# A change to a kernel

A Trainium2 kernel in raw Bass. Each change is traced through the code before it is run; then its result is given, and at the end why.

## The inputs

From the reference program:

~~~python
kernel_name = 'mk_sandwich_d1_jaxref_r4_3895c6'
_drawn_inputs = setup_inputs
def setup_inputs(seed: int=0):
    np.random.seed(seed)
    _w = jnp.asarray
    def _L0_attn_setup():
        import jax, jax.numpy as jnp
        import numpy as np
        import math
        B, S, D = (4, 512, 256)
        H = 16
        HD = D // H
        DL = 64
        LAMBDA_DECAY = 0.01
        key = jax.random.key(seed)
        ks = jax.random.split(key, 8)
        sc = lambda fan_in: 1.0 / math.sqrt(fan_in)
        return {'x': jax.random.normal(ks[0], (B, S, D), dtype=jnp.float32), 'W_q': jax.random.normal(ks[1], (D, D), dtype=jnp.float32) * sc(D), 'W_k': jax.random.normal(ks[2], (D, D), dtype=jnp.float32) * sc(D), 'W_v': jax.random.normal(ks[3], (D, D), dtype=jnp.float32) * sc(D), 'W_o': jax.random.normal(ks[4], (D, D), dtype=jnp.float32) * sc(D), 'W_down_kv': jax.random.normal(ks[5], (D, DL), dtype=jnp.float32) * sc(D), 'W_up_k': jax.random.normal(ks[6], (DL, D), dtype=jnp.float32) * sc(DL), 'W_up_v': jax.random.normal(ks[7], (DL, D), dtype=jnp.float32) * sc(DL)}
    _L0_attn_in = _L0_attn_setup()
    def _L0_ffn_setup():
        import jax, jax.numpy as jnp
        import numpy as np
        HIDDEN = 256
        N_ROUTED = 16
        N_SHARED = 2
        TOP_K = 2
        MID_R = HIDDEN // 4
        MID_S = HIDDEN // 2
        key = jax.random.key(seed)
        ks = jax.random.split(key, 8)
        s = 0.02
        return {'x': jax.random.normal(ks[0], (2, 256, HIDDEN), dtype=jnp.float32), 'router_w': jax.random.normal(ks[1], (HIDDEN, N_ROUTED), dtype=jnp.float32) * s, 'wg_r': jax.random.normal(ks[2], (N_ROUTED, HIDDEN, MID_R), dtype=jnp.float32) * s, 'wu_r': jax.random.normal(ks[3], (N_ROUTED, HIDDEN, MID_R), dtype=jnp.float32) * s, 'wd_r': jax.random.normal(ks[4], (N_ROUTED, MID_R, HIDDEN), dtype=jnp.float32) * s, 'wg_s': jax.random.normal(ks[5], (N_SHARED, HIDDEN, MID_S), dtype=jnp.float32) * s, 'wu_s': jax.random.normal(ks[6], (N_SHARED, HIDDEN, MID_S), dtype=jnp.float32) * s, 'wd_s': jax.random.normal(ks[7], (N_SHARED, MID_S, HIDDEN), dtype=jnp.float32) * s}
    _L0_ffn_in = _L0_ffn_setup()
    _d = {'L0_attn_x': _L0_attn_in['x'], 'L0_attn_W_q': _L0_attn_in['W_q'], 'L0_attn_W_k': _L0_attn_in['W_k'], 'L0_attn_W_v': _L0_attn_in['W_v'], 'L0_attn_W_o': _L0_attn_in['W_o'], 'L0_attn_W_down_kv': _L0_attn_in['W_down_kv'], 'L0_attn_W_up_k': _L0_attn_in['W_up_k'], 'L0_attn_W_up_v': _L0_attn_in['W_up_v'], 'L0_ffn_router_w': _L0_ffn_in['router_w'], 'L0_ffn_wg_r': _L0_ffn_in['wg_r'], 'L0_ffn_wu_r': _L0_ffn_in['wu_r'], 'L0_ffn_wd_r': _L0_ffn_in['wd_r'], 'L0_ffn_wg_s': _L0_ffn_in['wg_s'], 'L0_ffn_wu_s': _L0_ffn_in['wu_s'], 'L0_ffn_wd_s': _L0_ffn_in['wd_s']}
    _x0 = _d['L0_attn_x']
    _d['L0_attn_x'] = jax.random.normal(jax.random.fold_in(jax.random.key(seed), 1), (2, 2048, 256), dtype=_x0.dtype)
    del _x0
    return _d
def setup_inputs(seed=0):
    import zlib
    import numpy as np
    out = dict(_drawn_inputs(seed))
    spreads = {}
    factors = {}
    for name, (base, spread) in spreads.items():
        noise = np.random.default_rng([zlib.crc32(name.encode()), seed]).standard_normal(out[name].shape)
        drawn = base * np.exp(spread * noise) if base else spread * noise
        out[name] = jnp.asarray(drawn.astype(out[name].dtype))
    for name, factor in factors.items():
        out[name] = (out[name] * factor).astype(out[name].dtype)
    return out
~~~

## The kernel

This version passes the check below. Parts that the changes do not touch are left out, as marked.

~~~python
import numpy as np
import concourse.bass as bass
from concourse import mybir
from contextlib import ExitStack
F32 = mybir.dt.float32
U32 = mybir.dt.uint32
I32 = mybir.dt.int32
BF16 = mybir.dt.bfloat16
F32R = mybir.dt.float32r
ALU = mybir.AluOpType
ACT = mybir.ActivationFunctionType
AX = mybir.AxisListType
P = 128
B, S, D = 2, 2048, 256
T = B * S
H, HD = 16, 16
# ... lines 17 to 20 left out
KT = S // P
CH = 512
QC = S // CH
CT = CH // P
NB = T // CH
# ... lines 26 to 38 left out
NT = 48
ROWS_X = NE * S
# ... lines 41 to 43 left out
def emit(nc, io):
    ctx = ExitStack()
    with ctx:
        sb = lambda n, s, d=F32: ctx.enter_context(nc.sbuf_tensor(n, s, d))
        given = []
        def sem(n):
            given.append(nc.alloc_semaphore(n))
            return given[-1]
# ... lines 52 to 66 left out
        dram = lambda n, s: nc.dram_tensor(n, s, F32, kind="Internal").ap()
        attn_dram = dram("attn_dram", [T, D])
        halves_dram = nc.dram_tensor("halves_dram", [4, B * H, HD, 2, S], F32, kind="Internal").ap()
        xs_dram = [dram(f"xs_dram{b}", [ROWS_X, D]) for b in range(B)]
        y_dram = [dram(f"y_dram{b}", [NT * P, D]) for b in range(B)]
# ... lines 72 to 79 left out
        with nc.If(beyond == 1):
# ... lines 81 to 83 left out
            common["sem"] = lambda n: nc.alloc_semaphore("s_" + n)
# ... lines 85 to 97 left out
def store_parts(sp, parts_dram, part, rows, cols, which, done):
    for a in range(2):
        dst = parts_dram[2 * which + a].rearrange("i h d s -> i (h d) s")[:, rows, cols]
        sp.dma_start(dst.rearrange("i r s -> r i s"), part[:, which, a]).then_inc(done, 16)
def load_stack(sp, stack, parts_dram, m, par, done):
    for kind in range(4):
        src = parts_dram[kind].rearrange("i h d s -> i (h d) s")[:, bass.ds(m * HD, HD)]
        for pt, row, count in ((0, 0, 3), (1, 3, 2), (2, 5, 1)):
            parts = src[pt:pt + 1].to_broadcast([count, HD, S]) if kind < 2 else src[0:count]
            sp.dma_start(stack[row * HD:(row + count) * HD, par, kind, :], parts).then_inc(done, 16)
def store_halves(sp, halves_dram, part, rows, c, which, done):
    at = (c % 2) * (S // 2) + (c // 2) * CH if which == 0 else c * CH
    cols = slice(at, at + CH) if isinstance(at, int) else bass.ds(at, CH)
    for a in range(2):
        dst = halves_dram[2 * which + a].rearrange("h d i s -> (h d) i s")[rows, :, cols]
        sp.dma_start(dst, part[:, which, a]).then_inc(done, 16)
def load_halves(sp, K_st, Q_st, halves_dram, m, par, done):
    for a in range(2):
        keys = halves_dram[2 + a].rearrange("h d i s -> (h d) i s")[bass.ds(m * HD, HD)]
        queries = halves_dram[a].rearrange("h d i s -> (h d i) s")[bass.ds(m * 2 * HD, 2 * HD)]
        for g in range(2):
            for i in range(2):
                at = g * TILE_ROWS + 2 * HD * i
                src = keys[:, i:i + 1, :].to_broadcast([HD, 2, S])
                sp.dma_start(K_st[at:at + 2 * HD, par, a, :].bitcast(F32), src).then_inc(done, 16)
                src = queries[:, g * (S // 2):(g + 1) * (S // 2)]
                sp.dma_start(Q_st[at:at + 2 * HD, par, a, :].bitcast(F32), src).then_inc(done, 16)
def prologue(nc, io, sem, ident, xT, V_all, decay, small, w_qk, w_unit, K_st, Q_st, work, ps, halves_dram, **_):
# ... lines 126 to 136 left out
    xn = carve(work, 8192, 2, CT, D)
    bn = carve(small, 0, NB, CT, 6)
    mv = carve(small, 192, NB, CT, 2)
    ve = carve(small, 256, NB, CT)
    rs = carve(small, 288, NB, CT)
    mhalf = carve(small, 320, CT)
# ... lines 143 to 152 left out
    stats, aggr, var_eps, rstd, xn_ready = sem("stats"), sem("aggr"), sem("var_eps"), sem("rstd"), sem("xn_ready")
# ... lines 154 to 159 left out
    with nc.Block() as block:
        @block.sync
        def _(sp):
# ... lines 163 to 186 left out
            sp.wait_ge(xn_ready, NB)
# ... lines 188 to 192 left out
        def _(pool):
            nc.gpsimd.memset(mhalf, -0.5).then_inc(half_set, 1)
            pool.wait_ge(half_set, 1)
            for n in range(NB):
                pool.wait_ge(var_eps, n + 1)
                nc.gpsimd.tensor_tensor(rs[:, n], ve[:, n], mhalf, ALU.pow).then_inc(shift_c, 1)
                pool.wait_ge(shift_c, n + 1)
                nc.gpsimd.tensor_tensor(shift[:, n], neg_mean[:, n], rs[:, n], ALU.mult).then_inc(rstd, 1)
# ... lines 201 to 204 left out
        def _(dve):
# ... lines 206 to 225 left out
            nc.vector.tensor_tensor(w_kv, w_k, w_v, ALU.add).then_inc(kv_sum, 1)
            nc.vector.tensor_copy(w_qk[:, 0], w_q)
            for n in range(NB):
# ... lines 229 to 231 left out
                i.then_inc(stats, 1)
                dve.wait_ge(stats, n + 1)
# ... lines 234 to 238 left out
                nc.vector.tensor_scalar(ve[:, n], mv[:, n, :, 1], LN_EPS, None, ALU.add).then_inc(var_eps, 1)
# ... lines 240 to 250 left out
        def _(pe):
# ... lines 252 to 301 left out
        def _(act):
# ... lines 303 to 306 left out
            def normalise(n):
                act.wait_ge(rstd, n + 1)
# ... lines 309 to 326 left out
def attention(nc, sem, ident, xT, V_all, decay, small, w_qk, w_unit, K_st, Q_st, work, ps, attn_dram, halves_dram, first_block, **_):
# ... lines 328 to 333 left out
    dmask, _ = diagonal_masks(small)
# ... lines 335 to 346 left out
    wait = lambda eng, name, v: eng.wait_ge(s_[name], v + PRIME)
# ... lines 348 to 378 left out
        at = s * P % HALF
# ... lines 380 to 388 left out
    with nc.Block() as block:
        @block.sync
        def _(sp):
            def store_att(it):
                wait(sp, "att_sb", 2 * it + 2)
                dst = attn_dram.rearrange("(b t p) (u d) -> b u p t d", b=B, p=P, d=2 * HD)
                sp.dma_start(dst[bass.ds(it // (H // 2), 1), bass.ds(it % (H // 2), 1)].rearrange("b u p t d -> p (b u t) d"), att).then_inc(s_["att_out"], 16)
            def pair(it, prep, first, last):
                for par in range(2):
                    n = it * 2 + par
                    end = last and par
                    if par == 1 and prep:
                        for which in range(2):
                            wait(sp, "prep_sb", 2 * it + which + 1)
                            store_halves(sp, halves_dram, part, bass.ds((it // PPU + 1) * P, P), it % PPU, which, s_[f"out{which}"])
                    if not end:
                        wait(sp, "sc_ps", n * NHALF)
                        if not first or par:
# ... lines 407 to 409 left out
                    if par == 0 and not first:
                        store_att(it - 1)
                    if end:
                        wait(sp, "att_out", 16 * H // 2)
                        wait(sp, "w", NPAIR - PPU)
                        wait(sp, "proj_ps", PREPS)
                        wait(sp, "prep_sb", PREPS)
# ... lines 417 to 426 stand in the diff
            first_block["gpsimd_start"](pool)
            prime(pool, "vg", "w", "att_out", "stk0", "stk1", "out0", "out1")
            def values(m, par):
                nc.gpsimd.tensor_copy(Vg[:, par, :, 0:HD], V_all[:, bass.ds(m, 1)].rearrange("p o k d -> p (o k) d")).then_inc(s_["vg"], 1)
            def weights(half):
                nc.gpsimd.tensor_copy(w_unit[:, :, :, :], w_qk[:, :, :, bass.ds(half * P, P)]).then_inc(s_["w"], 1)
# ... lines 433 to 437 left out
            def pair(it, prep, first, last):
                for par in range(2):
# ... lines 440 to 443 left out
                    if not (last and par):
                        wait(pool, "pv_done", n * NSTEP)
                        values(n + 1, 1 - par)
                    else:
                        wait(pool, "prep_sb", PREPS)
                        nc.gpsimd.tensor_tensor(after_bd, bound[:, 0:1], bound[:, 1:2], ALU.mult)
                        nc.gpsimd.partition_all_reduce(bound_all, bound, P, bass.bass_isa.ReduceOp.max).then_inc(bd_all, 1)
                        first_block["first_factors"](pool, 0)
# ... lines 452 to 454 left out
        def _(dve):
# ... lines 456 to 523 left out
        def _(pe):
# ... lines 525 to 593 left out
        def _(act):
# ... lines 595 to 622 left out
def prologue_shifted(nc, io, sem, ident, xT, V_all, decay, small, w_qk, w_unit, stack, part, work, ps, parts_dram, **_):
# ... lines 624 to 634 left out
    xn = carve(work, 8192, 2, CT, D)
    bn = carve(small, 0, NB, CT, 6)
    mv = carve(small, 192, NB, CT, 2)
    ve = carve(small, 256, NB, CT)
    rs = carve(small, 288, NB, CT)
    mhalf = carve(small, 320, CT)
# ... lines 641 to 649 left out
    stats, aggr, var_eps, rstd, xn_ready = sem("stats"), sem("aggr"), sem("var_eps"), sem("rstd"), sem("xn_ready")
# ... lines 651 to 656 left out
    with nc.Block() as block:
        @block.sync
        def _(sp):
# ... lines 660 to 688 left out
        def _(pool):
            nc.gpsimd.memset(mhalf, -0.5).then_inc(half_set, 1)
            pool.wait_ge(half_set, 1)
            for n in range(NB):
                pool.wait_ge(var_eps, n + 1)
                nc.gpsimd.tensor_tensor(rs[:, n], ve[:, n], mhalf, ALU.pow).then_inc(shift_c, 1)
                pool.wait_ge(shift_c, n + 1)
                nc.gpsimd.tensor_tensor(shift[:, n], neg_mean[:, n], rs[:, n], ALU.mult).then_inc(rstd, 1)
# ... lines 697 to 699 left out
                if n >= NB - 4:
                    if n == NB - 4:
                        pool.wait_ge(w_set, 1)
                    pool.wait_ge(rstd, n + 1)
# ... lines 704 to 706 left out
                    pool.wait_ge(rows_set, n - (NB - 4) + 1)
        @block.vector
        def _(dve):
# ... lines 710 to 733 left out
            nc.vector.tensor_tensor(w_kv, w_k, w_v, ALU.add).then_inc(kv_sum, 1)
            nc.vector.tensor_copy(w_qk[:, 0], w_q)
            for n in range(NB):
# ... lines 737 to 739 left out
                i.then_inc(stats, 1)
                dve.wait_ge(stats, n + 1)
# ... lines 742 to 746 left out
                nc.vector.tensor_scalar(ve[:, n], mv[:, n, :, 1], LN_EPS, None, ALU.add).then_inc(var_eps, 1)
# ... lines 748 to 758 left out
        def _(pe):
# ... lines 760 to 809 left out
        def _(act):
# ... lines 811 to 814 left out
            def normalise(n):
                act.wait_ge(rstd, n + 1)
# ... lines 817 to 834 left out
def attention_shifted(nc, sem, ident, xT, V_all, decay, small, w_qk, w_unit, stack, part, work, ps, attn_dram, parts_dram, first_block, **_):
# ... lines 836 to 861 left out
    wait = lambda eng, name, v: eng.wait_ge(s_[name], v + PRIME)
# ... lines 863 to 871 left out
    def guarded(eng, slot, body, counts):
# ... lines 873 to 877 left out
        with eng.Else():
            for name, count in counts.items():
                eng.sem_inc(s_[name], count)
# ... lines 881 to 907 left out
    with nc.Block() as block:
        @block.sync
        def _(sp):
            def store_att(it):
                wait(sp, "att_sb", 2 * it + 2)
                dst = attn_dram.rearrange("(b t p) (u d) -> b u p t d", b=B, p=P, d=2 * HD)
                sp.dma_start(dst[bass.ds(it // (H // 2), 1), bass.ds(it % (H // 2), 1)].rearrange("b u p t d -> p (b u t) d"), att).then_inc(s_["att_out"], 16)
# ... lines 915 to 921 left out
            def pair(it, prep, first, last):
                for par in range(2):
                    n = it * 2 + par
                    end = last and par
                    if not end:
                        wait(sp, "sc_ps", n * NHALF)
                        if not first:
# ... lines 929 to 931 left out
                    if par == 0 and not first:
                        store_att(it - 1)
                    if end:
                        wait(sp, "att_out", 16 * H // 2)
                        wait(sp, "w", NPAIR - PPU)
                        wait(sp, "proj_ps", 2 * (NPAIR - PPU))
                        wait(sp, "prep_sb", 2 * (NPAIR - PPU))
# ... lines 939 to 944 stand in the diff
                            store_parts(sp, parts_dram, part, bass.ds((it // PPU + 1) * P, P), chunk_at(it % PPU), which, s_[f"out{which}"])
                    if not end:
                        guarded(sp, it + par, lambda: shift_rows(n + 1, 1 - par), {"mx_rows": 6 * 16})
# ... lines 948 to 954 stand in the diff
            first_block["gpsimd_start"](pool)
            prime(pool, "dg", "bd_all", "vg", "w", "att_out", "stk0", "stk1", "out0", "out1", "mx_rows")
            def values(m, par):
                nc.gpsimd.tensor_copy(Vg[:, par, :, 0:HD], V_all[:, bass.ds(m, 1)].rearrange("p o k d -> p (o k) d")).then_inc(s_["vg"], 1)
            def weights(half):
                nc.gpsimd.tensor_copy(w_unit[:, :, :, :], w_qk[:, :, :, bass.ds(half * P, P)]).then_inc(s_["w"], 1)
            def bounds(slot):
                wait(pool, "bd", slot + 1)
                nc.gpsimd.tensor_tensor(after_bd, bound[:, 0:1], bound[:, 1:2], ALU.mult)
                nc.gpsimd.partition_all_reduce(bound_all, bound, P, bass.bass_isa.ReduceOp.max).then_inc(s_["bd_all"], 1)
# ... lines 965 to 971 left out
            def place_diagonal(n, par, kt):
# ... lines 973 to 975 left out
                at = slice(kt * P, (kt + 1) * P)
# ... lines 977 to 996 left out
        def _(dve):
# ... lines 998 to 1043 left out
            def maxima(m, par, bank):
# ... lines 1045 to 1069 left out
                for c in range(QC):
                    wait(dve, "z_ps", m * QC + c + 1)
                    nc.vector.tensor_tensor(diag_s[:, par, chunk(c)], diag_s[:, par, chunk(c)], ps[:, bank], ALU.add).then_inc(s_["z_add"], 1)
# ... lines 1073 to 1100 left out
        def _(pe):
# ... lines 1102 to 1210 left out
        def _(act):
# ... lines 1212 to 1238 left out
def layer(nc, io, sem, ident, xT, V_all, decay, small, w_qk, w_unit, stack, part, work, ps, attn_dram, xs_dram, y_dram, attend, **rest):
    SG, SU, DOWN, GU, TR, R = 0, 1, (2, 3), (4, 7), 5, 6
    T1, Y, T2, LG, RK = 0, 2, 4, 6, 7
    x1 = V_all[:, :, :, :].rearrange("p h k d -> p h (k d)")
# ... lines 1243 to 1255 left out
    wts = carve(free, 1296, B * KT, 2)
# ... lines 1257 to 1271 left out
    zs = carve(work, 0, B * KT, D)
# ... lines 1273 to 1280 left out
    res = [at_in, x_in]
    aT, hid_s = carve(work, 15360, KD, CH), carve(work, 16384, NSH, CH)
    yg = [xT[:, par, 0:CT * 2 * D].rearrange("p (j i d) -> p j i d", j=CT, i=2) for par in range(2)]
    tail = part[:, :, :, :, :].rearrange("p a b i c -> p (a b i c)").bitcast(F32)
    y, xn0, x1b = (carve(tail, i * CT * D, CT, D) for i in range(3))
    xn = [xn0, x1b]
    AFTER_ATT = 1088
    bn = [carve(small, AFTER_ATT + 24 * i, CT, 6) for i in range(3)]
    mv = [carve(small, AFTER_ATT + 72 + 8 * i, CT, 2) for i in range(3)]
    var = [carve(small, AFTER_ATT + 96 + 4 * i, CT) for i in range(3)]
    rstd = [carve(small, AFTER_ATT + 108 + 4 * i, CT) for i in range(3)]
    mhalf, neg_mean, shift2 = carve(small, AFTER_ATT + 120, CT), carve(small, AFTER_ATT + 124, CT), carve(small, AFTER_ATT + 128, CT)
    neg_mean3, shift3 = carve(small, AFTER_ATT + 132, CT), carve(small, AFTER_ATT + 136, CT)
# ... lines 1294 to 1297 left out
    w_r = carve(small, AFTER_ATT + 616, KD, NE)
    a_in, xr_in, c_in, zero_in, gu_in, dr_in = (sem(n) for n in ("a_in", "xr_in", "c_in", "zero_in", "gu_in", "dr_in"))
    r_ps, r_cp, r_dv, r_link, pool_set = (sem("f_" + n) for n in ("r_ps", "r_cp", "r_dv", "r_link", "pool_set"))
    ve1, rs1, ve2, rs2, sh2, x1_sb, x1_kept, xn_sb, lsub_sb, ex_sb, both_sb = (sem("f_" + n) for n in (
# ... lines 1302 to 1314 stand in the diff
        if v > 0:
            eng.wait_ge(s, v)
    by_block = lambda ap: ap.rearrange("(n j p) d -> p n j d", j=CT, p=P)
    a_dram = by_block(attn_dram)
    x_dram = by_block(io["L0_attn_x"].rearrange("b s d -> (b s) d"))
# ... lines 1320 to 1371 stand in the diff
        sequence += [(n, u) for u in uses.get(what, ())]
    turn = {ru: i for i, ru in enumerate(sequence)}
    PAIRED = turn[(6, T1)]
# ... lines 1375 to 1380 left out
    def copies(i):
        return sum(u < LG for _, u in sequence[:i])
    def copied(eng, r, use):
        eng.wait_ge(r_cp, copies(turn[(r, use)] + 1))
    def taken(eng, i):
        need(eng, r_cp, copies(i))
        need(eng, r_dv, i - copies(i))
    def bank_of(i):
        if i < RK:
            return R
        return (R, TR if i < PAIRED else SG)[i % 2]
    def load_attention(sp, m):
        need(sp, r_ps, turn[(m - 1, T1 + 1)] + 1 if m else 0)
# ... lines 1394 to 1446 left out
    def copy_out(act, r, use):
        if use >= LG:
# ... lines 1449 to 1452 left out
        if use < Y:
            e = nc.scalar.copy(aT[:, use - T1], bank)
        elif use < T2:
            if use == Y:
                need(act, x1_sb, r)
            h = 2 * (use - Y)
            e = nc.scalar.copy(y[:, h:h + 2], bank.rearrange("p (j d) -> p j d", j=2))
        else:
            e = nc.scalar.copy(xT[:, use - T2, chunk_at(r)], bank)
        e.then_inc(r_cp, 1)
    def second_norm(act, r):
        act.wait_ge(sh2, r + 1)
# ... lines 1465 to 1471 stand in the diff
    def keep_x1(act, r):
        act.wait_ge(xn_sb, 1)
        nc.scalar.copy(x1[:, tiles_at(0), :], x1b).then_inc(x1_kept, 1)
# ... lines 1475 to 1477 left out
    def first_factors(pool, r):
        pool.wait_ge(ve1, r + 1)
        nc.gpsimd.tensor_tensor(rstd[0], var[0], mhalf, ALU.pow).then_inc(rs1, 1)
    def second_factors(pool, r):
        pool.wait_ge(ve2, r + 1)
        need(pool, xn_sb, r)
        nc.gpsimd.tensor_tensor(rstd[1], var[1], mhalf, ALU.pow).then_inc(rs2, 1)
        pool.wait_ge(rs2, r + 1)
        nc.gpsimd.tensor_tensor(shift2, neg_mean, rstd[1], ALU.mult).then_inc(sh2, 1)
# ... lines 1487 to 1491 left out
    def statistics(dve, i, src):
        for j in range(CT):
            i_ = nc.vector.bn_stats(bn[i][:, j], src(j))
        link(dve, i_)
        nc.vector.memset(var[i], LN_EPS)
        for j in range(CT):
            i_ = nc.vector.bn_aggr(mv[i][:, j], bn[i][:, j])
        link(dve, i_)
    def first_statistics(dve, r):
        copied(dve, r, Y + 1)
        statistics(dve, 0, lambda j: y[:, j])
        nc.vector.tensor_tensor(var[0], var[0], mv[0][:, :, 1], ALU.add).then_inc(ve1, 1)
    def first_norm(dve, r):
        dve.wait_ge(rs1, r + 1)
        for j in range(CT):
            i_ = nc.vector.tensor_scalar(y[:, j], y[:, j], mv[0][:, j, 0:1], rstd[0][:, j:j + 1], ALU.subtract, ALU.mult)
        i_.then_inc(yn_sb, 1)
    def first_sum(dve, r):
        dve.wait_ge(yn_sb, r + 1)
        dve.wait_ge(xr_in, r * 16 + 16)
        nc.vector.tensor_tensor(x1_of(r), y, x_in, ALU.add).then_inc(x1_sb, 1)
    def second_statistics(dve, r):
# ... lines 1514 to 1517 left out
        nc.vector.tensor_tensor(var[1], var[1], mv[1][:, :, 1], ALU.add).then_inc(ve2, 1)
    def bc(v, w):
        return v.unsqueeze(2).to_broadcast([P, CT, w])
    def logits_less_max(dve, r):
        bank = ps[:, bank_of(turn[(r, LG)]), 0:CT * NE].rearrange("p (j e) -> p j e", j=CT)
        dve.wait_ge(r_ps, turn[(r, LG)] + 1)
# ... lines 1524 to 1528 left out
    def top_picks(dve, r):
        dve.wait_ge(ex_sb, r + 1)
        nc.vector.tensor_reduce(zsum, ex, AX.X, ALU.add)
        for j in range(CT):
            i_ = nc.vector.max(top[:, j], ex[:, j])
        link(dve, i_)
        nc.vector.scalar_tensor_tensor(den, zsum, TOP_EPS, top[:, :, 0], ALU.mult, ALU.add)
        for j in range(CT):
            i_ = nc.vector.max_index(idx[:, j], top[:, j], ex[:, j])
        i_.then_inc(idx_sb, 1)
    def top_weights(dve, r):
# ... lines 1540 to 1547 left out
        nc.vector.tensor_tensor(both[:, r % 2], picks[:, tiles_at(r), 0], picks[:, tiles_at(r), 1], ALU.add).then_inc(both_sb, 1)
# ... lines 1549 to 1558 left out
    def place(dve, r):
        bank = ps[:, bank_of(turn[(r, RK)])]
        dve.wait_ge(r_ps, turn[(r, RK)] + 1)
# ... lines 1562 to 1568 left out
        nc.vector.tensor_copy(put_at[:, tiles_at(r)], row_at[:, tiles_at(r)]).then_inc(put_sb, 1)
# ... lines 1570 to 1586 left out
    def rows_of_tiles(dve, b):
# ... lines 1588 to 1593 left out
        nc.vector.scalar_tensor_tensor(one(rows_tab)[:, b], one(tile_e), float(S), one(tile_r), ALU.mult, ALU.add).then_inc(tab_sb, 1)
    wide_ = carve(scratch, 0, KT, 2, NE)
    gap, last, over = (carve(scratch2, 32 * i, KT, 2) for i in range(3))
# ... lines 1597 to 1599 left out
        at = tokens(b)
# ... lines 1601 to 1613 left out
        at = tokens(b)
# ... lines 1615 to 1617 left out
    def rows_of_tokens(dve, b):
        at = tokens(b)
# ... lines 1620 to 1622 left out
        nc.vector.tensor_tensor(get_at[:, at], gap, last, ALU.add).then_inc(get_sb, 1)
# ... lines 1624 to 1650 left out
    def gpsimd_start(pool):
        nc.gpsimd.memset(mhalf, -0.5).then_inc(pool_set, 1)
# ... lines 1653 to 1685 left out
    first_block = dict(sync=sync_first, next_block=sync_next, weights=sync_weights, gpsimd_start=gpsimd_start, gpsimd=gpsimd_first,
# ... lines 1687 to 1689 left out
                       second_norm=second_norm, first_factors=first_factors, second_factors=second_factors, T1=T1, Y=Y, T2=T2, LG=LG)
    att_stored = attend(nc=nc, io=io, sem=sem, ident=ident, xT=xT, V_all=V_all, decay=decay, small=small, w_qk=w_qk, w_unit=w_unit,
                        stack=stack, part=part, work=work, ps=ps, attn_dram=attn_dram, first_block=first_block, **rest)
    def pair_no(b, i):
        return b * NP + i
    PAIRS = B * NP
    with nc.Block() as block:
        @block.sync
        def _(sp):
            rows = {}
            def fetch(b, i):
                if not 0 <= i < NP:
                    return
                g = pair_no(b, i)
                if i == 0:
                    sp.wait_ge(tab_sb, b + 1)
                if i % 2 == 0:
                    _, values = nc.values_load_multi_w_load_instructions(rows_tab[0:1, b, 2 * i:2 * i + 4], engines=[mybir.EngineType.SP],
# ... lines 1708 to 1715 stand in the diff
            def keep(b, i):
                if not 0 <= i < NP:
                    return
# ... lines 1719 to 1727 stand in the diff
                elif what == "LX" and n < NB:
                    load_x(sp, n)
                elif what == "FE":
                    for i in range(3):
                        fetch(n, i)
                elif what == "P":
                    if at[0] >= 0:
                        fetch(n, at[0] + 3)
                    keep(n, at[0] - 2)
# ... lines 1737 to 1759 stand in the diff
                    pool.wait_ge(get_sb, b + 1)
                    for par in range(2):
                        pool.wait_ge(y_out[par], 16 * NP // 2 * (b + 1))
                if j == 0:
# ... lines 1764 to 1778 stand in the diff
                elif what == "S2":
                    second_factors(pool, n)
                elif what == "SC":
                    scatter(n, at[0])
                elif what == "GA":
                    gather(n, at[0])
                elif what == "F3":
                    third_factors(n)
        @block.scalar
        def _(act):
            experts = {}
            def silu(r, h):
# ... lines 1791 to 1793 left out
                need(act, hid_sb, 2 * (r - 1) + h + 1 if r else 0)
                nc.scalar.activation(gate_s[h], ps[:, up_banks(r, h)[0]], ACT.Silu).then_inc(silu_sb, 1)
            def keep_sums(r, half):
                act.wait_ge(sd_ps, 2 * r + half + 1)
                dst = zs[:, r * CT + 2 * half:r * CT + 2 * half + 2]
                nc.scalar.copy(dst, ps[:, down_banks(r)[half]].rearrange("p (j d) -> p j d", j=2)).then_inc(zs_sb, 1)
            def slot(b, i):
                if 0 <= i < NP:
                    g = pair_no(b, i)
                    act.wait_ge(gu_ps, g + 1)
                    need(act, hr_sb, g - 1)
# ... lines 1805 to 1809 left out
                    if i % 2 == 0:
                        _, values = nc.values_load_multi_w_load_instructions(exp_tab[0:1, b, 2 * i:2 * i + 4], engines=[mybir.EngineType.Activation],
                                                                             min_val=0, max_val=(NE - 1) * 2 * MR)
                        experts[i], experts[i + 1] = values[1], values[3]
                    need(act, dn_ps, g - 1)
                    nc.scalar.copy(w_b[MR:P, g % 2], w_dr[MR:P, bass.ds(experts[i] * 2, D)]).then_inc(wb_sb, 1)
                if 0 <= i - 2 < NP:
                    g = pair_no(b, i - 2)
# ... lines 1818 to 1828 stand in the diff
            for what, n, *at in ORDER:
                if what in ("T1", "Y", "T2"):
                    for use in uses[what]:
                        copy_out(act, n, use)
                elif what == "EX":
# ... lines 1834 to 1836 left out
                elif what == "N2":
                    second_norm(act, n)
                elif what == "U":
                    silu(n, at[0])
                elif what == "Z":
# ... lines 1842 to 1844 left out
                elif what == "N3":
                    third_norm(n, at[0])
        @block.tensor
        def _(pe):
# ... lines 1849 to 1896 left out
            def load_experts(b, i):
                if 0 <= i < NP and i % 2 == 0:
                    _, values = nc.values_load_multi_w_load_instructions(exp_tab[0:1, b, 2 * i:2 * i + 4], engines=[mybir.EngineType.PE],
# ... lines 1900 to 1949 left out
        def _(dve):
            def hidden(r, h):
                dve.wait_ge(su_ps, 2 * r + h + 1)
                dve.wait_ge(silu_sb, 2 * r + h + 1)
                need(dve, sd_ps, 2 * r)
                nc.vector.tensor_tensor(hid_s[:, h], gate_s[h], ps[:, up_banks(r, h)[1]], ALU.mult).then_inc(hid_sb, 1)
            def slot(b, i):
                if 0 <= i + 1 < NP:
                    g = pair_no(b, i + 1)
                    dve.wait_ge(tr_ps, g + 1)
                    need(dve, gu_ps, g - 1)
                    nc.vector.tensor_copy(xsT[:, g % 2].rearrange("p k a t -> p (k a t)"), ps[:, TR]).then_inc(tr_sb, 1)
                if 0 <= i - 1 < NP:
                    g = pair_no(b, i - 1)
                    dve.wait_ge(hT_ps, g + 1)
                    need(dve, dn_ps, g - 1)
                    nc.vector.tensor_copy(hT[:, g % 2], ps[:, GU[g % 2], 2 * P:3 * P]).then_inc(hT_sb, 1)
                if 0 <= i < NP:
                    g = pair_no(b, i)
                    dve.wait_ge(gate_sb, g + 1)
# ... lines 1970 to 2005 stand in the diff
                elif what == "N1":
                    if at[0] == 0:
                        first_norm(dve, n)
                    else:
                        first_sum(dve, n)
                elif what == "S2":
                    second_statistics(dve, n)
                elif what == "EX":
                    logits_less_max(dve, n)
                elif what == "TP":
# ... lines 2016 to 2019 left out
                elif what == "PL":
                    place(dve, n)
                elif what == "CA":
                    carry_on(dve, n)
                elif what == "H":
# ... lines 2025 to 2027 left out
                elif what == "TB":
# ... lines 2029 to 2083 left out
~~~

## The check

Each version is built for the chip and then run in the instruction-level simulator with its race detector on. The run must end, and the outputs must be finite and agree with the reference within bounds. A version can fail by a data race, a semaphore race, a deadlock, NaN or inf, wrong values, a read of memory that it has not written, or a refusal by the build. The simulator fills memory that was never written with NaN and refuses most reads of bytes that still belong to an earlier tile. The race detector takes semaphore waits and drains, with what follows from them, as order. Queue order serves between TensorE's matmuls and transposes, except in the row-tile case below; on another engine it does not order a compute instruction's write after an earlier compute instruction's read, whatever the distance. It also counts as data races, when nothing orders them, two engines on one PSUM bank and 32-partition quadrant, reads included; two matmuls from different row tiles of one tiling mode into one bank and quadrant; and two Pool instructions in which different Q7 cores both read or both write the same 16 partitions, the cores being counted from each operand's start partition. A wait on an engine's compute instruction covers its earlier compute instructions. Most reads of SBUF or PSUM bytes last written under another tensor's name are refused, padding included.

## Change 1, to the kernel above

~~~diff
--- before.py
+++ after.py
@@ -417,10 +417,10 @@
                         first_block["sync"](sp)
                         wait(sp, "sc_ps", n * NHALF)
                         first_block["weights"](sp, 0)
+                        first_block["next_block"](sp)
             pairs(sp, pair)
             wait(sp, "sc_ps", B * H * NHALF)
             first_block["weights"](sp, 1)
-            first_block["next_block"](sp)
             store_att(NPAIR - 1)
         @block.gpsimd
         def _(pool):
@@ -939,6 +939,7 @@
                         first_block["sync"](sp)
                         wait(sp, "sc_ps", n * NHALF)
                         first_block["weights"](sp, 0)
+                        first_block["next_block"](sp)
                     if par == 0 and prep:
                         for which in range(2):
                             wait(sp, "prep_sb", 2 * it + which + 1)
@@ -948,7 +949,6 @@
             pairs(sp, pair)
             wait(sp, "sc_ps", B * H * NHALF)
             first_block["weights"](sp, 1)
-            first_block["next_block"](sp)
             store_att(NPAIR - 1)
         @block.gpsimd
         def _(pool):
@@ -1302,13 +1302,13 @@
         "ve1", "rs1", "ve2", "rs2", "sh2", "x1_sb", "x1_kept", "xn_sb", "lsub_sb", "ex_sb", "both_sb"))
     yn_sb, idx_sb, bn3_sb = sem("f_yn_sb"), sem("f_idx_sb"), sem("f_bn3_sb")
     put_sb, get_sb, tab_sb = sem("f_put_sb"), sem("f_get_sb"), sem("f_tab_sb")
-    put_done = [sem(f"put_done{i}") for i in range(2)]
+    put_done = [[sem(f"put_done{par}{i}") for i in range(2)] for par in range(2)]
     sg_ps, su_ps, silu_sb, hid_sb, sd_ps, zs_sb = (sem("f_" + n) for n in ("sg_ps", "su_ps", "silu_sb", "hid_sb", "sd_ps", "zs_sb"))
     xs_in = [sem(f"xs_in{i}") for i in range(3)]
     tr_ps, tr_sb, gu_ps, gate_sb, wb_sb, hr_sb, hT_ps, hT_sb, dn_ps, y_done = (sem("f_" + n) for n in (
         "tr_ps", "tr_sb", "gu_ps", "gate_sb", "wb_sb", "hr_sb", "hT_ps", "hT_sb", "dn_ps", "y_done"))
     y_out = [sem(f"y_out{i}") for i in range(2)]
-    yg_in = [sem(f"yg_in{i}") for i in range(2)]
+    yg_in = [[sem(f"yg_in{par}{i}") for i in range(2)] for par in range(2)]
     first_sb, sum_sb, ve3, rs3, sh3, zn_sb, res_sb = (sem("f_" + n) for n in ("first_sb", "sum_sb", "ve3", "rs3", "sh3", "zn_sb", "res_sb"))
     out_done = [sem(f"out_done{i}") for i in range(2)]
     def need(eng, s, v):
@@ -1320,52 +1320,54 @@
     out_dram = by_block(io["out"].rearrange("b s d -> (b s) d"))
     tiles_at = lambda n: slice(n * CT, (n + 1) * CT)
     x1_of = lambda r: x1b if r == 0 else x1[:, tiles_at(r), :]
+    PARTS = [(n, 0, CT) for n in range(NB - 1)] + [(NB - 1, 0, CT // 2), (NB - 1, CT // 2, CT // 2)]
+    tiles_of_part = lambda q: [PARTS[q][0] * CT + PARTS[q][1] + j for j in range(PARTS[q][2])]
     NP = NT // 2
     ORDER = [("T1", 1), ("LA", 2), ("EX", 0), ("KX", 0), ("Y", 1), ("TP", 0, 0), ("TP", 0, 1), ("RK", 0), ("U", 0, 0), ("PL", 0), ("CA", 0),
-             ("S1", 1), ("U", 0, 1), ("N1", 1, 0), ("N1", 1, 1), ("LX", 2), ("H", 0, 0), ("S2", 1), ("H", 0, 1), ("N2", 1), ("SC", 0, 0), ("SC", 0, 1)]
+             ("S1", 1), ("SC", 0, 0), ("U", 0, 1), ("N1", 1, 0), ("N1", 1, 1), ("LX", 2), ("H", 0, 0), ("S2", 1), ("H", 0, 1), ("N2", 1), ("SC", 0, 1)]
     for r in (1, 2):
-        ORDER += [("T1", r + 1), ("LA", r + 2), ("D", r - 1, 0), ("Y", r + 1), ("Z", r - 1, 0), ("T2", r), ("D", r - 1, 1), ("S1", r + 1),
-                  ("SC", r - 1, 2), ("SC", r - 1, 3), ("LG", r), ("Z", r - 1, 1), ("N1", r + 1, 0), ("N1", r + 1, 1), ("LX", r + 2), ("U", r, 0), ("EX", r), ("U", r, 1), ("S2", r + 1),
+        ORDER += [("T1", r + 1), ("LA", r + 2), ("D", r - 1, 0), ("Y", r + 1), ("Z", r - 1, 0), ("T2", r), ("D", r - 1, 1), ("SC", r - 1, 2), ("S1", r + 1),
+                  ("SC", r - 1, 3), ("LG", r), ("Z", r - 1, 1), ("N1", r + 1, 0), ("N1", r + 1, 1), ("LX", r + 2), ("U", r, 0), ("EX", r), ("U", r, 1), ("S2", r + 1),
                   ("TP", r, 0), ("TP", r, 1), ("H", r, 0), ("RK", r), ("H", r, 1), ("N2", r + 1), ("PL", r), ("CA", r), ("SC", r, 0), ("SC", r, 1)]
-    ORDER += [("SC", 2, 2), ("SC", 2, 3), ("T2", 3), ("T1", 4), ("LA", 5), ("LG", 3), ("D", 2, 0), ("EX", 3), ("Z", 2, 0), ("Y", 4), ("D", 2, 1), ("TP", 3, 0), ("TP", 3, 1),
-              ("RK", 3), ("Z", 2, 1), ("S1", 4), ("PL", 3), ("SC", 3, 0), ("N1", 4, 0), ("N1", 4, 1), ("LX", 5), ("SC", 3, 1)]
-    ORDER += [("T1", 5), ("LA", 6), ("S2", 4), ("U", 3, 0), ("TB", 0, 0), ("Y", 5), ("N2", 4), ("SC", 3, 2), ("H", 3, 0), ("T2", 4), ("U", 3, 1), ("S1", 5),
-              ("TB", 0, 1), ("TB", 0, 2), ("LG", 4), ("N1", 5, 0), ("N1", 5, 1), ("LX", 6), ("SC", 3, 3), ("H", 3, 1), ("TB", 0, 3), ("EX", 4), ("D", 3, 0), ("S2", 5),
-              ("Z", 3, 0), ("FE", 0), ("D", 3, 1), ("TP", 4, 0), ("TP", 4, 1), ("Z", 3, 1), ("RK", 4), ("N2", 5), ("PL", 4), ("CA", 4), ("SC", 4, 0), ("SC", 4, 1)]
+    ORDER += [("D", 2, 0), ("SC", 2, 2), ("T2", 3), ("Z", 2, 0), ("T1", 4), ("LA", 5), ("LG", 3), ("Y", 4), ("EX", 3), ("D", 2, 1), ("S1", 4), ("SC", 2, 3), ("Z", 2, 1),
+              ("TP", 3, 0), ("TP", 3, 1), ("N1", 4, 0), ("U", 3, 0), ("RK", 3), ("N1", 4, 1), ("LX", 5), ("PL", 3), ("S2", 4), ("SC", 3, 0), ("N2", 4)]
+    ORDER += [("T1", 5), ("LA", 6), ("TB", 0, 0), ("TB", 0, 1), ("T2", 4), ("SC", 3, 1), ("H", 3, 0), ("Y", 5), ("LG", 4), ("SC", 3, 2), ("S1", 5), ("SC", 3, 3), ("U", 3, 1),
+              ("TB", 0, 2), ("TB", 0, 3), ("EX", 4), ("N1", 5, 0), ("N1", 5, 1), ("LX", 6), ("H", 3, 1), ("FE", 0), ("TP", 4, 0), ("D", 3, 0), ("Z", 3, 0), ("D", 3, 1),
+              ("S2", 5), ("TP", 4, 1), ("Z", 3, 1), ("RK", 4), ("N2", 5), ("PL", 4), ("CA", 4), ("SC", 4, 0), ("SC", 4, 1)]
     for r, i in ((5, -1), (6, 5)):
         ORDER += [("T1", r + 1), ("LA", r + 2), ("P", 0, i), ("T2", r), ("FR", 0, 2 * r - 10), ("P", 0, i + 1), ("LG", r), ("Y", r + 1), ("EX", r), ("FR", 0, 2 * r - 9),
-                  ("P", 0, i + 2), ("S1", r + 1), ("SC", r - 1, 2), ("SC", r - 1, 3), ("P", 0, i + 3), ("TP", r, 0), ("N1", r + 1, 0), ("P", 0, i + 4),
-                  ("TP", r, 1), ("RK", r), ("N1", r + 1, 1), ("LX", r + 2), ("P", 0, i + 5), ("PL", r), ("S2", r + 1), ("CA", r), ("N2", r + 1), ("SC", r, 0), ("SC", r, 1)]
-    ORDER += [("SC", 6, 2), ("SC", 6, 3), ("T2", 7), ("P", 0, 11), ("LG", 7), ("P", 0, 12), ("EX", 7), ("P", 0, 13), ("TP", 7, 0), ("P", 0, 14), ("TP", 7, 1), ("RK", 7), ("P", 0, 15), ("PL", 7)]
+                  ("P", 0, i + 2), ("SC", r - 1, 2), ("S1", r + 1), ("SC", r - 1, 3), ("P", 0, i + 3), ("TP", r, 0), ("N1", r + 1, 0), ("P", 0, i + 4),
+                  ("N1", r + 1, 1), ("LX", r + 2), ("TP", r, 1), ("RK", r), ("S2", r + 1), ("P", 0, i + 5), ("PL", r), ("CA", r), ("N2", r + 1), ("SC", r, 0), ("SC", r, 1)]
+    ORDER += [("SC", 6, 2), ("SC", 6, 3), ("P", 0, 11), ("T2", 7), ("P", 0, 12), ("LG", 7), ("EX", 7), ("P", 0, 13), ("TP", 7, 0), ("P", 0, 14), ("TP", 7, 1), ("RK", 7), ("P", 0, 15), ("PL", 7)]
     ORDER += [("SC", 7, j) for j in range(CT)]
     ORDER += [("P", 0, 16), ("TB", 1, 0), ("P", 0, 17), ("TB", 1, 1), ("P", 0, 18), ("TB", 1, 2), ("P", 0, 19), ("TB", 1, 3), ("P", 0, 20), ("FR", 1, 0), ("P", 0, 21),
               ("FR", 1, 1), ("P", 0, 22), ("FR", 1, 2), ("P", 0, 23), ("FE", 1), ("FR", 1, 3), ("U", 4, 0), ("P", 0, 24), ("H", 4, 0), ("P", 0, 25), ("U", 4, 1)]
-    behind = {i: [] for i in range(-1, NP + 2)}
+    behind = {i: [] for i in range(-1, NP + 12)}
     behind[-1] += [("H", 4, 1)]
     behind[0] += [("D", 4, 0), ("Z", 4, 0)]
     behind[1] += [("D", 4, 1), ("Z", 4, 1)]
-    behind[NP + 2] = []
-    for n, i in enumerate((6, 10, 14, 18)):
+    for n, i in enumerate((7, 12, 17, 22)):
         for j in range(CT):
-            behind[4 * n + j - 1].append(("GA", n, j))
+            behind[5 * n + j - 1].append(("GA", n, j))
         for k in range(4):
             behind[i + k].append(("SM", n, k))
         behind[i + 4] += [("ST", n, 0)]
         behind[i + 5] += [("ST", n, 1), ("F3", n)]
-        behind[i + 6].append(("N3", n, 0))
-        behind[i + 7].append(("N3", n, 1))
-        behind[i + 8].append(("AD", n))
+        behind[i + 7].append(("N3", n, 0))
+        behind[i + 8].append(("N3", n, 1))
+        behind[i + 9].append(("AD", n))
     for i in range(-1, NP + 2):
         ORDER += [("P", 1, i)] + behind[i]
     gathers = lambda n: [("GA", n, j) for j in range(CT)]
-    sums = lambda n: [("SM", n, k) for k in range(4)]
-    stats = lambda n: [("ST", n, 0), ("ST", n, 1)]
-    norm = lambda n: [("N3", n, 0), ("N3", n, 1)]
-    ORDER += gathers(4) + gathers(5) + [("U", 5, 0), ("H", 5, 0)] + behind[NP + 2] + [("U", 5, 1), ("H", 5, 1), ("U", 6, 0), ("D", 5, 0), ("D", 5, 1), ("Z", 5, 0), ("Z", 5, 1), ("U", 6, 1)]
+    sums = lambda q: [("SM", q, k) for k in range(4)]
+    stats = lambda q: [("ST", q, 0), ("ST", q, 1)]
+    norm = lambda q: [("N3", q, 0), ("N3", q, 1)]
+    last = behind[NP + 2] + behind[NP + 3]
+    ORDER += gathers(4) + [("U", 5, 0)] + last + [("H", 5, 0), ("U", 5, 1)] + gathers(5) + norm(3) + [("H", 5, 1), ("U", 6, 0), ("AD", 3), ("D", 5, 0), ("D", 5, 1), ("Z", 5, 0), ("Z", 5, 1), ("U", 6, 1)]
     ORDER += sums(4) + [("H", 6, 0)] + stats(4) + [("F3", 4)] + gathers(6) + [("U", 7, 0), ("H", 6, 1), ("D", 6, 0)] + norm(4) + [("D", 6, 1), ("Z", 6, 0), ("Z", 6, 1), ("U", 7, 1)]
     ORDER += sums(5) + [("H", 7, 0), ("AD", 4)] + stats(5) + [("F3", 5)] + gathers(7) + [("H", 7, 1), ("D", 7, 0), ("D", 7, 1)] + norm(5) + [("Z", 7, 0), ("Z", 7, 1)]
     ORDER += sums(6) + [("AD", 5)] + stats(6) + [("F3", 6)] + norm(6)
-    ORDER += sums(7) + stats(7) + [("F3", 7), ("AD", 6)] + norm(7) + [("AD", 7)]
+    ORDER += sums(7) + stats(7) + [("F3", 7), ("AD", 6)] + norm(7) + sums(8) + stats(8) + [("F3", 8), ("AD", 7)] + norm(8) + [("AD", 8)]
     uses = {"T1": (T1, T1 + 1), "Y": (Y, Y + 1), "T2": (T2, T2 + 1), "LG": (LG,), "RK": (RK,)}
     sequence = [(0, u) for u in range(RK)]
     for what, n, *_ in ORDER:
@@ -1465,7 +1467,8 @@
         if r == 1:
             act.wait_ge(x1_kept, 1)
         if r >= 2:
-            act.wait_ge(put_done[r % 2], 128 * (r // 2))
+            for i in range(2):
+                act.wait_ge(put_done[r % 2][i], 16 * CT * (r // 2))
         for j in range(CT):
             i_ = nc.scalar.activation(xn[r % 2][:, j], x1_of(r)[:, j], ACT.Identity, bias=shift2[:, j:j + 1], scale=rstd[1][:, j:j + 1])
         i_.then_inc(xn_sb, 1)
@@ -1708,8 +1711,8 @@
                                                                          min_val=0, max_val=ROWS_X - P)
                     rows[0], rows[1] = values[0:2], values[2:4]
                 if i == 0:
-                    for par in range(2):
-                        sp.wait_ge(put_done[par], 128 * 2 * (b + 1))
+                    for done in put_done[0] + put_done[1]:
+                        sp.wait_ge(done, 16 * CT * 2 * (b + 1))
                 need(sp, tr_ps, g - 2)
                 for a in range(2):
                     sp.dma_start(xs[:, g % 3, a], xs_dram[b][bass.ds(rows[i % 2][a], P), :]).then_inc(xs_in[g % 3], 16)
@@ -1719,9 +1722,10 @@
                 g = pair_no(b, i)
                 sp.wait_ge(y_done, g + 1)
                 sp.dma_start(y_dram[b][2 * i * P:2 * (i + 1) * P, :].rearrange("(a p) d -> p a d", p=P), y_sb[:, g % 2]).then_inc(y_out[g % 2], 16)
-            def store(n):
-                sp.wait_ge(res_sb, n + 1)
-                sp.dma_start(out_dram[:, n], res[n % 2]).then_inc(out_done[n % 2], 16)
+            def store(q):
+                n, first, count = PARTS[q]
+                sp.wait_ge(res_sb, q + 1)
+                sp.dma_start(out_dram[:, n, first:first + count], res[q % 2][:, 0:count]).then_inc(out_done[q % 2], 16)
             for what, n, *at in ORDER:
                 if what == "LA" and n < NB:
                     load_attention(sp, n)
@@ -1737,23 +1741,22 @@
                 elif what == "AD":
                     store(n)
             for par in range(2):
-                sp.wait_ge(out_done[par], 16 * NB // 2)
+                sp.wait_ge(out_done[par], 16 * len(PARTS[par::2]))
         @block.gpsimd
         def _(pool):
-            def few_calls(done, k):
-                k -= 1
-                if k >= 0:
-                    n = k // (2 * CT)
-                    pool.wait_ge(done[n % 2], 16 * (2 * CT * (n // 2) + k % (2 * CT) + 1))
+            def few_calls(done, t, i):
+                if t >= 0:
+                    n = t // CT
+                    pool.wait_ge(done[n % 2][i], 16 * (CT * (n // 2) + t % CT + 1))
             def scatter(r, j):
                 if j == 0:
                     pool.wait_ge(zero_in, 16 * B)
                     pool.wait_ge(put_sb, r + 1)
                     pool.wait_ge(xn_sb, r + 1)
                 for i in range(2):
-                    few_calls(put_done, 2 * CT * r + 2 * j + i)
+                    few_calls(put_done, r * CT + j - 1, i)
                     at = put_at[:, r * CT + j, i:i + 1]
-                    nc.gpsimd.indirect_dma_start(xs_dram[r // 4], bass.IndirectOffsetOnAxis(ap=at, axis=0), xn[r % 2][:, j], None).then_inc(put_done[r % 2], 16)
+                    nc.gpsimd.indirect_dma_start(xs_dram[r // 4], bass.IndirectOffsetOnAxis(ap=at, axis=0), xn[r % 2][:, j], None).then_inc(put_done[r % 2][i], 16)
             def gather(n, j):
                 b = n // 4
                 if n % 4 == 0 and j == 0:
@@ -1764,15 +1767,16 @@
                     need(pool, sum_sb, 2 * (n - 1))
                 for i in range(2):
                     if n < 4:
-                        few_calls(yg_in, 2 * CT * n + 2 * j + i)
+                        few_calls(yg_in, n * CT + j - 1, i)
                     at = get_at[:, n * CT + j, i:i + 1]
-                    nc.gpsimd.indirect_dma_start(yg[n % 2][:, j, i], None, y_dram[b], bass.IndirectOffsetOnAxis(ap=at, axis=0)).then_inc(yg_in[n % 2], 16)
-            def third_factors(n):
-                pool.wait_ge(ve3, n + 1)
-                need(pool, zn_sb, n)
-                nc.gpsimd.tensor_tensor(rstd[2], var[2], mhalf, ALU.pow).then_inc(rs3, 1)
-                pool.wait_ge(rs3, n + 1)
-                nc.gpsimd.tensor_tensor(shift3, neg_mean3, rstd[2], ALU.mult).then_inc(sh3, 1)
+                    nc.gpsimd.indirect_dma_start(yg[n % 2][:, j, i], None, y_dram[b], bass.IndirectOffsetOnAxis(ap=at, axis=0)).then_inc(yg_in[n % 2][i], 16)
+            def third_factors(q):
+                _, _, count = PARTS[q]
+                pool.wait_ge(ve3, q + 1)
+                need(pool, zn_sb, q)
+                nc.gpsimd.tensor_tensor(rstd[2][:, 0:count], var[2][:, 0:count], mhalf[:, 0:count], ALU.pow).then_inc(rs3, 1)
+                pool.wait_ge(rs3, q + 1)
+                nc.gpsimd.tensor_tensor(shift3[:, 0:count], neg_mean3[:, 0:count], rstd[2][:, 0:count], ALU.mult).then_inc(sh3, 1)
             for what, n, *at in ORDER:
                 if what == "S1":
                     first_factors(pool, n)
@@ -1818,11 +1822,12 @@
                     act.wait_ge(dn_ps, g + 1)
                     need(act, y_out[g % 2], 16 * (g // 2))
                     nc.scalar.copy(y_sb[:, g % 2], ps[:, DOWN[0]:DOWN[1] + 1, 0:D]).then_inc(y_done, 1)
-            def third_norm(n, half):
+            def third_norm(q, half):
+                tiles = tiles_of_part(q)
                 if half == 0:
-                    act.wait_ge(sh3, n + 1)
-                for j in (2 * half, 2 * half + 1):
-                    t = n * CT + j
+                    act.wait_ge(sh3, q + 1)
+                for j in range(half * len(tiles) // 2, (half + 1) * len(tiles) // 2):
+                    t = tiles[j]
                     i_ = nc.scalar.activation(zs[:, t], zs[:, t], ACT.Identity, bias=shift3[:, j:j + 1], scale=rstd[2][:, j:j + 1])
                 if half:
                     i_.then_inc(zn_sb, 1)
@@ -1970,36 +1975,42 @@
                     need(dve, hT_ps, g - 1)
                     ups = ps[:, GU[g % 2], 0:2 * P].rearrange("p (a i m) -> p a i m", a=2, i=2)[:, :, 1]
                     nc.vector.tensor_tensor(hid_r[:, g % 2], gate_r[:, g % 2], ups, ALU.mult).then_inc(hr_sb, 1)
-            def add_result(n, i, half):
+            def add_result(q, i, half):
+                n, first, count = PARTS[q]
+                tiles = tiles_of_part(q)
                 if i == 0 and half == 0:
-                    dve.wait_ge(yg_in[n % 2], 128 * (n // 2 + 1))
+                    for done in yg_in[n % 2]:
+                        dve.wait_ge(done, 16 * (CT * (n // 2) + first + count))
                     dve.wait_ge(zs_sb, 2 * n + 2)
                 if i:
-                    dve.wait_ge(first_sb, 2 * n + half + 1)
-                for j in (2 * half, 2 * half + 1):
-                    t = n * CT + j
-                    i_ = nc.vector.scalar_tensor_tensor(zs[:, t], yg[n % 2][:, j, i], wts[:, t, i:i + 1], zs[:, t], ALU.mult, ALU.add)
+                    dve.wait_ge(first_sb, 2 * q + half + 1)
+                for t in tiles[half * count // 2:(half + 1) * count // 2]:
+                    i_ = nc.vector.scalar_tensor_tensor(zs[:, t], yg[n % 2][:, t % CT, i], wts[:, t, i:i + 1], zs[:, t], ALU.mult, ALU.add)
                 i_.then_inc(sum_sb if i else first_sb, 1)
-            def third_sums(n):
-                dve.wait_ge(sum_sb, 2 * n + 2)
-                need(dve, sh3, n)
-                for j in range(CT):
-                    i_ = nc.vector.bn_stats(bn[2][:, j], zs[:, n * CT + j])
+            def third_sums(q):
+                dve.wait_ge(sum_sb, 2 * q + 2)
+                need(dve, sh3, q)
+                for j, t in enumerate(tiles_of_part(q)):
+                    i_ = nc.vector.bn_stats(bn[2][:, j], zs[:, t])
                 i_.then_inc(bn3_sb, 1)
-            def third_statistics(n):
-                dve.wait_ge(bn3_sb, n + 1)
+            def third_statistics(q):
+                _, _, count = PARTS[q]
+                dve.wait_ge(bn3_sb, q + 1)
                 nc.vector.memset(var[2], LN_EPS)
-                for j in range(CT):
+                for j in range(count):
                     i_ = nc.vector.bn_aggr(mv[2][:, j], bn[2][:, j])
                 link(dve, i_)
-                nc.vector.tensor_scalar(neg_mean3, mv[2][:, :, 0], -1.0, None, ALU.mult)
-                nc.vector.tensor_tensor(var[2], var[2], mv[2][:, :, 1], ALU.add).then_inc(ve3, 1)
-            def result(n):
-                dve.wait_ge(zn_sb, n + 1)
+                nc.vector.tensor_scalar(neg_mean3[:, 0:count], mv[2][:, 0:count, 0], -1.0, None, ALU.mult)
+                nc.vector.tensor_tensor(var[2][:, 0:count], var[2][:, 0:count], mv[2][:, 0:count, 1], ALU.add).then_inc(ve3, 1)
+            def result(q):
+                n, _, count = PARTS[q]
+                tiles = tiles_of_part(q)
+                at = slice(tiles[0], tiles[0] + count)
+                dve.wait_ge(zn_sb, q + 1)
                 if n == 0:
                     dve.wait_ge(x1_kept, 1)
-                need(dve, out_done[n % 2], 16 * (n // 2))
-                nc.vector.tensor_tensor(res[n % 2], zs[:, tiles_at(n)], x1[:, tiles_at(n), :], ALU.add).then_inc(res_sb, 1)
+                need(dve, out_done[q % 2], 16 * (q // 2))
+                nc.vector.tensor_tensor(res[q % 2][:, 0:count], zs[:, at], x1[:, at, :], ALU.add).then_inc(res_sb, 1)
             for what, n, *at in ORDER:
                 if what == "S1":
                     first_statistics(dve, n)
~~~

### Trace

1. The diff, in order:
- Both attention bodies: `first_block["next_block"](sp)` moves from after `weights(sp, 1)` to after `weights(sp, 0)` in the last slot.
- `put_done` and `yg_in` become 2x2 semaphores, by block parity and pick `i`.
- `PARTS` and `tiles_of_part` are new; block 7 becomes parts 7 and 8, of two tiles each.
- `ORDER` and `behind` are rearranged, with `behind` growing to key `NP + 11`.
- `second_norm` and `fetch` wait on split scatter semaphores.
- `store`, `third_factors`, `third_norm`, `add_result`, `third_sums`, `third_statistics` and `result` take a part `q`; `res[q % 2]` and `out_done[q % 2]` follow it.
- `few_calls` now takes `(done, t, i)`, and the scatter and gather increments use `[parity][i]`.

2. The move of `next_block`. Does it load something not yet stored? Its body, `sync_next`, is left out. Before it, the same branch waits `att_out` at `16 * H // 2` = 128, `proj_ps` and `prep_sb`, and then `sc_ps` at `n * NHALF`. The skipped wait is `sc_ps` at `B * H * NHALF`. Whether its destination needs that later wait cannot be decided on the printed lines, so this stays open and unweighted.

3. Scatter counts. `scatter(0, 0)`: t = -1, no wait. `scatter(0, 1)`: t = 0, waits `put_done[0][i]` at 16*(0+0+1) = 16, the one increment from j = 0. `scatter(1, 0)`: t = 3, n = 0, waits `put_done[0][i]` at 64. `scatter(2, 1)`: t = 8, n = 2, waits at 16*(4+0+1) = 80. The last, `scatter(7, 3)`: t = 30, n = 7, waits `put_done[1][i]` at 16*(12+2+1) = 240. Each semaphore has one call in flight, so no threshold is ambiguous. `second_norm(2)` waits 64 on both, the full four calls. `fetch` waits 128*(b+1) on all four; two blocks per parity per batch make 2*4*16 = 128. These counts agree.

4. Do the two scatters of one tile, now concurrent, collide in `xs_dram`? They write the rows of a token's two picks, through `put_at[..., i:i+1]`. The picks of one token are different experts, so its two rows differ; the rows of different tokens likely differ too. The Trainium skill demands unique indices only within one DMA and a wait only for overlapping bytes. A detector that uses the actual rows finds nothing; the printed lines do not show that it takes the whole tensor. This is a small risk.

5. `behind` keys. For n = 3, i = 22: SM at 22 to 25, ST at 26 and 27 with F3, N3 at 29 and 30, AD at 31. The loop covers -1 to 25; `last` covers 26 and 27; `norm(3)` and `("AD", 3)` are written out. For n = 2, i = 17: N3 at 24 and 25, AD at 26, which is in `last`. Each item occurs once.

6. Deadlock from the new order? `GA` for n = 2 sits at 9 to 12 and needs `sum_sb` 2, from SM 0 at 7 to 10 on VectorE, whose gathers lie at -1 to 2. `GA` for n = 3 at 14 to 17 needs 4, from SM 1 at 12 to 15, fed by gathers at 4 to 7. `gathers(5)` needs 8, from SM 3 at 22 to 25. `gathers(6)` follows `sums(4)` and `gathers(7)` follows `sums(5)`. `third_factors(0)` at 12 waits for statistics placed at 11 and 12 on VectorE, which do not wait for later Pool gathers. No cycle appears.

7. Output side. Parts 0, 2, 4, 6, 8 use `out_done[0]`, and 1, 3, 5, 7 use `out_done[1]`; the final waits are 16*5 and 16*4. `result(8)` needs `out_done[0]` at 64, four stores, each issued after the preceding one of that parity completed. `res[0][:, 0:2]` and `out_dram[:, 7, 2:4]` match in shape. `third_norm` with two tiles runs j = 0 and j = 1; with four it runs 0,1 and 2,3.

8. Statistics for a short part: `var[2]` is set whole, `bn_aggr` fills `mv` for two tiles, and the sums, pow and shift take `0:count`. The reuse of `bn` and `var` is behind `need(dve, sh3, q)`. These close.

9. The gather semaphores. For n below 4, `few_calls(yg_in, n * CT + j - 1, i)` makes each call wait for the previous of its `i`. For n of 4 and more the condition `if n < 4` skips it. What paces block 7? Only the j = 0 need on `sum_sb`, 2*6 = 12. So Pool issues eight gathers back to back, four on `yg_in[1][0]` and four on `yg_in[1][1]`, each adding 16. Before them each stands at 16*4*3 = 192, from blocks 1, 3 and 5.

10. Which waits read these? `add_result(q, 0, 0)` waits `16 * (CT * (n // 2) + first + count)`. For q = 5: 16*(8+0+4) = 192, all four calls in, so nothing is ambiguous. For q = 7: n = 7, first = 0, count = 2, giving 16*(12+0+2) = 224. That is two calls out of four in flight. For q = 8: 16*(12+2+2) = 256, the full total again.

11. Can 224 be met by the wrong calls? The calls j = 0 to 3 of one `i` share the semaphore and nothing waits between them. The Trainium skill on DMA says two DMAs through the same engine or queue are not ordered in completion, and that with two in flight sharing one semaphore the wait can pass on the later one's increments; it asks for one semaphore per in-flight slot. So j = 2 and j = 3, or partial counts of all four, may bring `yg_in[1][i]` from 192 to 224 while tile 0 or 1 has not landed.

12. Does another wait close it? VectorE then reads `yg[1][:, 0, i]` and `yg[1][:, 1, i]` by `scalar_tensor_tensor`. The other wait there, `zs_sb` at 16, concerns the shared-expert sums. `first_sb` is raised by VectorE itself. Neither covers the gathers. The original waited `128 * (n // 2 + 1)`, that is all eight calls, so it never met a partial total. The part split made the partial threshold, and the exemption for n of 4 and more remained.

13. Ranking. The wait at 224 can be met by different increments on the printed lines, with no dependence on values. The same gap leaves the `yg` read unordered against its gather, a data race that follows from it; the semaphore itself is the more direct report. If the checker assumed in-order completion on the Pool queue, the version would pass, but the skill denies that order. The forecast is a semaphore race on `yg_in[1][0]` or `yg_in[1][1]` at part 7.

Verdict before the run: it fails with a semaphore race (chance of passing: 22 in 100).

### Result

The version failed with a semaphore race.

~~~text
SemaphoreRace: DVE (I-14186) waits for semaphore $189 yg_in10 >= 224, which can be met by Pool (I-7043) (incremented it to 208), Pool (I-7049) (incremented it to 224) and also by Pool (I-7055) (incremented it to 240), Pool (I-7061) (incremented it to 256): on hardware the wait may pass after either.
~~~

## Trying a fix

Steps 10 and 11 found this: DVE's wait for `yg_in10 >= 224` is part 7's. Pool I-7043 and I-7049 are calls j = 0 and 1 of pick 0; I-7055 and I-7061, j = 2 and 3, can meet it too.

~~~diff
--- before.py
+++ after.py
@@ -1767,5 +1767,5 @@
                     need(pool, sum_sb, 2 * (n - 1))
                 for i in range(2):
-                    if n < 4:
+                    if n < 4 or (n, j) == (NB - 1, CT // 2):
                         few_calls(yg_in, n * CT + j - 1, i)
                     at = get_at[:, n * CT + j, i:i + 1]
~~~

At n = 7, j = 2, t is 29, so Pool waits for 224 on `yg_in[1][i]` before each pick's third call. The increments to 240 and 256 then follow those part 7 counts; part 8 still takes the total, 256. The wait needs only gathers already issued, so no deadlock is expected. A second fault could remain: the paired scatters into `xs_dram` or the moved `next_block`, whose body is left out. Chance of passing: 79 in 100.

The patched version passed the check.

The run confirms that pacing block 7's third calls closes the race and that the check finds no second fault behind it; the patched version was not run on a chip. It cures the fault: the increments to 240 and 256 come from calls issued after Pool's own wait for 224, so after the increments that VectorE's wait counts. Within each pick it gives up the overlap of tiles 0 and 1 with tiles 2 and 3 in block 7's gathers, and Pool's later work waits too. No other printed place needs mending.

## Why change 1 failed

A count on a shared semaphore says which DMAs landed only if it is the total issued, or if every further increment is ordered after the wait or after the increments that it counts. The Trainium skill's DMA page gives the ground: completion is not in issue order. Before the change VectorE waited for `128 * (n // 2 + 1)`, all eight calls of a block, so unpaced gathers did no harm. A chip could read stale `yg` tiles (not run).

The trace in hindsight. The forecast was right, and steps 9 to 11 decided it. Step 2 rested on the left-out `sync_next`, and step 4 left open how the detector treats the two concurrent scatters; the patched version keeps both the move and the scatters and passed, which settles these for the check only. The data race on `yg` named in step 13 follows from the same gap and goes with the same repair.

To carry over. When a block's consumer is split so that it waits for part of the DMAs issued on one semaphore, check whether the remaining DMAs can be in flight on that semaphore together with the counted ones; unless their increments are ordered after the wait or after the increments that it counts, the threshold is ambiguous.
